# A change to a kernel

A Trainium2 kernel in raw Bass for eight cores. Each change is traced through the code before it is run; then its result is given, and at the end why.

## The inputs

From the reference program:

~~~python
kernel_name = 'mk_prb_d2_jaxref_r8_6cacd9'
~~~

The reference program's inputs, by name, type and shape, before any split over the cores:

~~~text
L0_attn_x: float32 [4, 1024, 128]
L0_attn_lambdas: float32 [6, 1, 1, 128]
L0_attn_k_A: float32 [128, 64]
L0_attn_k_B: float32 [64, 128]
L0_attn_g_A: float32 [128, 128]
L0_attn_g_B: float32 [128, 128]
L0_attn_w_A: float32 [128, 64]
L0_attn_w_B: float32 [64, 128]
L0_attn_w_miu: float32 [1, 1, 128]
L0_attn_a_A: float32 [128, 64]
L0_attn_a_B: float32 [64, 128]
L0_attn_a_time: float32 [1, 1, 128]
L0_attn_x_A: float32 [128, 192]
L0_attn_x_B: float32 [6, 32, 128]
L0_attn_x_miu: float32 [1, 1, 128]
L0_attn_x_time: float32 [2, 64]
L0_attn_gn_gamma: float32 [128]
L0_attn_gn_beta: float32 [128]
L0_attn_rW: float32 [128, 128]
L0_attn_kW: float32 [128, 128]
L0_attn_vW: float32 [128, 128]
L0_attn_oW: float32 [128, 128]
L0_ffn_Wr: float32 [128, 8]
L0_ffn_W1: float32 [8, 128, 192]
L0_ffn_W2: float32 [8, 192, 128]
L0_ffn_W3: float32 [8, 128, 192]
L1_attn_Wq: float32 [128, 128]
L1_attn_Wk: float32 [128, 128]
L1_attn_Wv: float32 [128, 128]
L1_attn_Wo: float32 [128, 128]
L1_ffn_shared_w1: float32 [512, 128]
L1_ffn_shared_w2: float32 [128, 512]
L1_ffn_experts_w1: float32 [8, 512, 128]
L1_ffn_experts_w2: float32 [8, 128, 512]
L1_ffn_gate_w: float32 [8, 128]
~~~

## The kernel

This version passes the check below. Parts that the changes do not touch are left out, as marked.

~~~python
from contextlib import ExitStack
import numpy as np
import concourse.bass as bass
from concourse import mybir
ALU = mybir.AluOpType
ACT = mybir.ActivationFunctionType
AX = mybir.AxisListType
F32 = mybir.dt.float32
F32R = mybir.dt.float32r
BF16 = mybir.dt.bfloat16
I32 = mybir.dt.int32
U32 = mybir.dt.uint32
NCORES = 8
P = 128
NC = 8
NB = NC // 2
TOK = NB * P
FIRST = NB - 1
NFULL = NC - FIRST
FTOK = NFULL * P
LN_EPS = 1e-5
NG = 6
MIXK = 32
LORA = 64
NH = 2
HS = P // NH
NU = NH * NC
GN_EPS = 1e-5 * NH
LEVELS = [1, 2, 4, 8, 16, 32, 64]
HALF = P // 2
MASKED_LEVELS = 5
NE = 8
HID0 = 192
K0 = NE * HID0 // P
PAIR_TILES = 2 * HID0 // P
H1 = 16
D1 = P // H1
WIN = 64
QUAD = 4
VW = D1 + 1
HPG = 32 // D1
NDUOS = NB * H1 // (2 * QUAD)
DUOS = H1 // (2 * QUAD)
MASKED = -1.0e30
NF = NE + 1
K1 = 4
PACKS = {
# ... lines 48 to 54 left out
MIX_A, MIX_B = "wkva", "rg"
WARM = [8, 4]
XD_ON_DVE = [(0, "w"), (0, "v")]
G_NO = {g: n for n, g in enumerate("rwkvag")}
ENDS = [(0, 3), (3, NFULL)]
PARTS = [(0, 3), (3, NFULL)]
PAST_GROUPS = {f"p{h}": [(c, h) for c in range(FIRST)] for h in range(NH)}
FULL_GROUPS = {**{f"c{FIRST}{h}": [(FIRST, h)] for h in range(NH)},
               **{f"c{c}{h}": [(c, h), (c + 1, h)] for h in range(NH) for c in range(NB, NC, 2)}}
GROUPS = {**PAST_GROUPS, **FULL_GROUPS}
TILE_GROUPS = [[g for g in GROUPS if GROUPS[g][0][0] < NB], [g for g in GROUPS if GROUPS[g][0][0] >= NB]]
HEAD_PAIRS = [[tuple(g for g in GROUPS if GROUPS[g][0][0] == c) for c in (0, FIRST)], [tuple(g for g in GROUPS if GROUPS[g][0][0] == c) for c in range(NB, NC, 2)]]
UNIT = {pair: u for u, pair in enumerate(pair for g in GROUPS.values() for pair in g)}
def turned(T):
    return [(u, 1 if u < len(PAST_GROUPS) * FIRST else 3) for u in range(8 * T, 8 * T + 8)]
def units(group):
    first = UNIT[GROUPS[group][0]]
    return slice(first, first + len(GROUPS[group]))
SPLIT_FROM = 3
AHEAD = 2
def split_no(kind, k):
    return 2 * (k - SPLIT_FROM) + (kind == "gate")
KEPT_PARTS = [(0, 0), (0, 1), (1, 0)]
PAUSE = {"grow": 24}
def cost(step):
    kind, arg = step[0], step[1:]
    if kind == "lev":
        return len(GROUPS[arg[1][0]]) * (2 if arg[0] > 1 and arg[1][0] in PAST_GROUPS else 4)
    if kind == "inv":
        return 9
    if kind in ("hid", "gate") and arg[0] >= SPLIT_FROM:
        return 6
    if kind in ("out", "out3"):
        return 14
    if kind in ("miu", "low", "proj", "hid", "gate", "hid3", "gate3", "tok", "turn", "normb"):
        return 16 if kind == "tok" or arg[-1] == "k" and kind == "proj" else 8
    if kind in tuple("XUSY"):
        return {"X": 5, "U": 3, "S": 3, "Y": 7}[kind]
    return 0
def weave(*lists):
    spread = []
    for i, steps in enumerate(lists):
        spans = [PAUSE[s[0]] if s[0] in PAUSE else cost(s) for s in steps]
        at = 0
        for n, s in enumerate(steps):
            at = sum(spans[:n]) + spans[n] / 2 if s[0] not in PAUSE else at
            spread.append((at / sum(spans), i, s))
    return [s for _, _, s in sorted(spread, key=lambda x: x[:2])]
def schedule():
    fill = []
    for j in range(NE // 2):
        for k in range(PAIR_TILES * j, PAIR_TILES * (j + 1)):
            fill += [("hid", k), ("gate", k)]
        fill += [("out", j, half) for half in range(2) if j < NE // 2 - 1]
    fill += [(kind, j) for j in range(K0 // 4) for kind in ("hid3", "gate3")]
    fill += [("out3", half) for half in range(2)]
    fill += [("out", NE // 2 - 1, 0)]
    later = [("out", j, 1) for j in (NE // 2 - 2, NE // 2 - 1)]
    fill = [step for step in fill if step not in later]
    for product in [step for step in fill if step[0] in ("hid", "gate") and step[1] >= SPLIT_FROM]:
        for ahead, part in ((AHEAD + 1, "w_hi"), (AHEAD, "w_lo")):
            at = fill.index(product)
            while ahead:
                at -= 1
                ahead -= fill[at][0] not in ("w_hi", "w_lo")
            fill.insert(at, (part, *product))
    def filler(n):
        taken = []
        while n:
            taken.append(fill.pop(0))
            n -= taken[-1][0] not in ("w_hi", "w_lo")
        return taken
    def inverse(T):
        return [("inv", T, n, k) for n in LEVELS[1:] for k in "VD"]
    def levels(T):
        s = []
        for L in LEVELS:
            if L == LEVELS[0]:
                s += [("lev", 0, pair) for pair in HEAD_PAIRS[T] if pair[0] in FULL_GROUPS]
            s += [("lev", L, pair) for pair in HEAD_PAIRS[T]] + [("grow", L, T)]
        return s
    s = [("stats", 0), ("xnT", 0), ("stats", 1), ("mixin", 0), ("mix", 0), ("xnT", 1), ("miu", 0, "k"), ("mixin", 1),
         ("miu", 0, "w"), ("miu", 0, "a"), ("low", 0, "k"), ("mix", 1), ("miu3", "r"), *filler(1), ("miu", 0, "v"),
         ("low", 0, "w"), *filler(2), ("low", 0, "a"), *filler(2), ("logit0",), ("route0",),
         ("proj", 0, "k"), ("proj", 0, "w"), ("proj", 0, "a"), *filler(1), ("proj", 0, "r"), ("norm", 0), *filler(1),
         ("miu3", "g"), ("miu", 1, "k"), *filler(1), ("normb", 0), ("x_parts",), ("low", 0, "g"), ("miu", 1, "w"),
         ("proj", 0, "v"), *filler(1), ("proj", 0, "g"), ("miu", 1, "a"), *filler(1), ("miu", 1, "r"), *filler(1),
         ("miu", 1, "v"), *filler(1), ("miu", 1, "g")]
    own = [("low", 1, g) for g in "kwag"] + [("proj", 1, "k"), *filler(1), ("proj", 1, "w"), ("proj", 1, "a"), *filler(1), ("norm", 1),
           ("proj", 1, "r"), ("proj", 1, "v"), ("proj", 1, "g")]
    s += weave(levels(0), own + filler(2) + [("normb", 1)])
    s += [("inv0", 0), *filler(2), ("turn", 0), ("tok", 0), *filler(1)]
    s += weave(levels(1), inverse(0), filler(6))
    s += [("inv0", 1), *filler(2), ("turn", 1), ("tok", 1), ("bonus",), *filler(2)]
    s += weave(inverse(1), [(k, c) for c in range(NB) for k in "XUS"], filler(7))
    s += [("Y", FIRST)]
    n = len(fill)
    s += [("X", NB), *filler(n // 4), ("U", NB), *filler(n // 4), ("S", NB), ("Y", NB),
          ("X", NB + 1), *filler(len(fill) // 2), ("U", NB + 1), *filler(len(fill)), ("S", NB + 1), ("Y", NB + 1), ("gn", 0),
          ("X", NB + 2), ("gn_root", 0), later[0], ("U", NB + 2), ("gn_scale", 0), ("S", NB + 2), ("Y", NB + 2),
          ("X", NB + 3), ("f1", 0, 0), ("f1", 0, 1), ("zT", 0), later[1], ("U", NB + 3), ("o", 0), ("ln1", 0), ("ln1_root", 0),
          ("Y", NB + 3), ("ln1_norm", 0), ("gn", 1), ("x1T", 0), ("gn_root", 1), ("gn_scale", 1), ("qk", 0)]
    assert not fill
    att = [("sc", 0)]
    for n in range(NDUOS):
        att += [("pt", n), ("sc", n + 1), ("av", n)] if n < NDUOS - 1 else [("pt", n), ("av", n)]
    own_att = [att[:3 * NDUOS // 2], att[3 * NDUOS // 2:]]
    ends = {0: [("v", 0)], 1: [("zT", 1)], 2: [("logit1", 0), ("o", 1)], 3: [("ln1", 1)], 4: [("route1", 0)], 5: [("ln1_norm", 1)],
            7: [("x1T", 1)], 8: [("qk", 1)], 10: [("v", 1)], 12: [("logit1", 1)], 13: [("route1", 1)]}
    last = [("ctx", 1), ("cT", 1), ("o1", 1)]
    pairs = NF * K1 // 2
    sums = []
    for p in range(2):
        for j in range(pairs + (1 - p)):
            if j < pairs:
                s.append(("h1", p, j))
            if j < pairs and j % 2:
                e = turn1("y1", p, j // 2) + 2
                if e < 2 * NF:
                    s.append(("f1", e // NF, e % NF))
            if j:
                s.append(("hid1", p, j - 1))
            if p and j >= pairs - 4:
                s, sums = s + sums, []
            if j % 2 and j > 1:
                s.append(("y1", p, j // 2 - 1))
                sums.append(("sum1", p, j // 2 - 1))
            if p == 0 and j % 2 == 0:
                s += ends.get(j, [])
            if (p, j) == (0, 5):
                s.append(("ln1_root", 1))
            if own_att[0] or p and own_att[1]:
                s.append(own_att[0 if own_att[0] else 1].pop(0))
            elif p and last and (last[0][0] != "o1" or j % 2 == 0):
                s.append(last.pop(0))
            if (p, j) == (0, pairs):
                s.append(("ctx", 0))
            if (p, j) == (1, 0):
                s += [("y1", 0, NF - 1), ("cT", 0)]
                sums.append(("sum1", 0, NF - 1))
            if not p or j < pairs - 4:
                s, sums = s + sums, []
            if (p, j) == (1, 1):
                s.append(("o1", 0))
            if p == 0 and j % 2:
                s += ends.get(j, [])
    s += [("hid1", 1, pairs - 1), *sums, ("y1", 1, NF - 1), ("sum1", 1, NF - 1)]
    assert not any(own_att) and not last
    return s
def own_chunks(p):
    lo, hi = PARTS[p]
    return max(lo - 1, 0), hi - 1
def turn1(kind, p, n):
    return p * (NF if kind == "y1" else NF * K1 // 2) + n
def banks_of(step):
    kind, arg = step[0], step[1:]
    if kind in ("xnT", "norm", "normb"):
        return [f"{kind}{arg[0]}"]
    if kind == "mix":
        return [f"mixA{arg[0]}", f"mixB{arg[0]}"]
    if kind in ("logit0", "bonus"):
        return [kind]
    if kind == "miu3":
        return [f"miu3{arg[0]}"]
    if kind in ("miu", "low"):
        return [f"{kind}{arg[0]}{arg[1]}"]
    if kind == "proj":
        return [f"{arg[1]}{arg[0]}"]
    if kind == "lev":
        return [f"lev{arg[0]}_{g}" for g in arg[1]]
    if kind == "inv":
        T, n, k = arg
        return [f"inv{T}_{n}{way}" for way in ("VT" if (n, k) == (HALF, "V") else k)]
    if kind == "turn":
        return [f"turn{arg[0]}{q}" for q in range(2)]
    if kind == "tok":
        return [f"ktok{arg[0]}", f"btok{arg[0]}"]
    if kind in tuple("XUSY"):
        return [f"{kind}{arg[0]}"]
    if kind in ("hid", "gate", "hid3", "gate3"):
        return [f"{kind[0]}{3 if kind[-1] == '3' else 0}_{arg[0]}"]
    if kind == "out":
        return [f"y0_{2 * arg[0] + odd}_{arg[1]}" for odd in range(2)]
    if kind == "out3":
        return [f"y3_{odd}_{arg[0]}" for odd in range(2)]
    if kind in ("zT", "o", "x1T", "logit1", "cT", "o1"):
        return [f"{kind}_{arg[0]}"]
    if kind == "qk":
        return [f"{g}_{arg[0]}" for g in ("q1", "k1")]
    if kind == "v":
        return [f"{g}_{arg[0]}" for g in ("v1", "v1p")]
    if kind in ("sc", "pt"):
        return [f"{kind}{arg[0]}_{i}" for i in range(2)]
    if kind == "av":
        return [f"av{p}" for p in range(2) if arg[0] == DUOS * own_chunks(p)[0]]
    if kind in ("h1", "y1"):
        return [f"{kind}_{turn1(*step)}"]
    return []
SECOND_BANKS = {"v1_0": 2, "v1p_0": 3, "zT_1": 4, "logit1_0": 0, "o_1": 7, "x1T_1": 7, "q1_1": 7, "k1_1": 1, "v1_1": 7, "v1p_1": 1, "logit1_1": 1,
                "cT_0": 1, "o1_0": 0, "cT_1": 0, "o1_1": 1}
def psum_plan(steps):
    plan, turn, second = [], 0, False
    for step in steps:
        second = second or step[0] == "h1"
        for name in banks_of(step):
            if name.startswith("sc"):
                bank = int(name[-1])
            elif name.startswith("pt"):
                bank = 2 + int(name[-1])
            elif name.startswith("av"):
                bank = 4
            elif name.startswith("h1_"):
                bank = 5 + int(name[3:]) % 2
            elif name.startswith("y1_"):
                bank = 7
            elif second:
                bank = SECOND_BANKS[name]
            else:
                bank = turn % 8
                turn += 1
            plan.append((name, bank))
    return plan
def build(nc, io, out):
    steps = schedule()
    plan = psum_plan(steps)
    bank_of, turn_of, turns, fill_of, fills_of = {}, {}, [0] * 8, {}, [0] * 8
    for name, b in plan:
        bank_of[name], turn_of[name], fill_of[name] = b, turns[b], fills_of[b]
        turns[b] += 1
        fills_of[b] += not name.startswith("av")
    with ExitStack() as ctx:
        def sb(name, shape, dt=F32):
            return ctx.enter_context(nc.sbuf_tensor(name, shape, dt))
        def sem(name):
            return ctx.enter_context(nc.semaphore(name))
        banks = [ctx.enter_context(nc.psum_tensor(f"bank{b}", [P, 512], F32)) for b in range(8)]
        bank_filled = [sem(f"bank_filled{b}") for b in range(8)]
        bank_taken = [sem(f"bank_taken{b}") for b in range(8)]
        def bank(name):
            return banks[bank_of[name]]
        def wait_free(eng, name):
            if turn_of[name]:
                eng.wait_ge(bank_taken[bank_of[name]], turn_of[name])
        def is_filled(name):
            return bank_filled[bank_of[name]], fill_of[name] + 1
        def is_taken(name):
            return bank_taken[bank_of[name]], turn_of[name] + 1
        def fills(name):
            return bank_filled[bank_of[name]], 1
        def takes(name):
            return bank_taken[bank_of[name]], 1
        def region(name, cols):
            whole, used = sb(name, [P, cols]), [0]
            def cut(*shape, rows=P):
                n = int(np.prod(shape))
                v = whole[0:rows, used[0]:used[0] + n]
                used[0] += n
                assert used[0] <= cols, (name, used[0], cols)
                if len(shape) == 2:
                    v = v.rearrange("p (a b) -> p a b", a=shape[0])
                if len(shape) == 3:
                    v = v.rearrange("p (a b c) -> p a b c", a=shape[0], b=shape[1])
                return v
            return cut
        pack, W = {}, {}
        for name, columns in PACKS.items():
            pack[name] = sb(f"pack_{name}", [P, sum(n for _, _, n in columns)])
            at = 0
            for key, rows_, n in columns:
                W[key] = pack[name][0:rows_, at:at + n]
                at += n
        F1_parts = sb("F1_parts", [P, 2, 2, K1 * P], F32R)
        x1_parts = sb("x1_parts", [P, 2, TOK], F32R)
        W_parts = F1_parts[:].rearrange("p e h c -> p (e h c)").rearrange("p (i h c) -> p i h c", h=2, c=P)
        x0_parts = x1_parts
        experts0 = region("experts0", 2 * NE * HID0 + K0 * P)
        W1, W3, W2 = experts0(NE * HID0), experts0(NE * HID0), experts0(K0, P)
        assert 2 * NE * HID0 + K0 * P == NF * K1 * P
        F2 = W1.tensor[:, 0:NF * K1 * P].rearrange("p (k d) -> p k d", d=P)
        ident = sb("ident", [P, P])
# ... lines 335 to 376 left out
        comb = [sb("comb0", [P, NFULL, NE])]
        neg_max = sb("neg_max", [P, 2, 2, QUAD])
        cut = region("xd_inv", 4 * NC * P)
        xd = cut(4, NC * P)
# ... lines 381 to 390 left out
        def chain_view(*shape):
            nonlocal at
            n = int(np.prod(shape))
            v = mix_tensor[:, at:at + n].rearrange("p (a b) -> p a b", a=shape[0])
            at += n
            assert at <= sum(sizes)
            return v
        k_tok, b_tok = chain_view(NC, P), chain_view(NC, P)
        inv = chain_view(NU // 2, HALF)
        X, U = chain_view(NU, HS), chain_view(NU, HS)
# ... lines 401 to 406 left out
        def F1_of(n0, n1):
            n, whole = K1 * P, mix_tensor if n0 < F1_first else xd_tensor
            first = 0 if n0 < F1_first else F1_first
            return whole[:, (n0 - first) * n:(n1 - first) * n]
# ... lines 411 to 418 left out
        A = cut(NU, 4, P)
        A_tensor, at1 = A.tensor, 0
        def layer1_view(*shape):
            nonlocal at1
            n = int(np.prod(shape))
            v = A_tensor[:, at1:at1 + n]
            at1 += n
            assert at1 <= NU * 4 * P
            if len(shape) == 2:
                v = v.rearrange("p (a b) -> p a b", a=shape[0])
            if len(shape) == 3:
                v = v.rearrange("p (a b c) -> p a b c", a=shape[0], b=shape[1])
            return v
# ... lines 432 to 434 left out
        v1, v1p = layer1_view(NB, H1, VW), layer1_view(NB, H1, VW)
        prob = bk[:].rearrange("p a (i c) -> p a i c", i=2)
        pT = ra[:].rearrange("p a (i c) -> p a i c", i=2)
        ctx1 = layer1_view(NB, P)
        cT = layer1_view(TOK)
        acc1 = layer1_view(NB, P)
        prob_inv = layer1_view(NB, H1)
        comb.append(layer1_view(NB, NE))
        xn = act0[:, 0, :].rearrange("p (b d) -> p b d", b=NB)
        x_in = [sem("x_past_in"), sem("x_own_in")]
# ... lines 445 to 450 left out
        def made(name, k):
            assert k >= 1
            if name not in counts:
                counts[name] = sem(name)
            return counts[name], k
        def makes(name):
            if name not in counts:
                counts[name] = sem(name)
            counted[name] = counted.get(name, 0) + 1
            return counts[name], 1
        def settle(eng):
            eng.sem_inc(settled, 1)
        def cols(b, n=P):
            return slice(b * n, (b + 1) * n)
        def rows(h):
            return slice(h * HS, (h + 1) * HS)
        def tile_cols(T):
            return slice(T * TOK, (T + 1) * TOK)
        def full_cols(T):
            return slice(0, P) if T == 0 else slice(P, FTOK)
        def full_as_window(T):
            return slice(FIRST * P, NB * P) if T == 0 else slice(TOK, 2 * TOK)
        def halves_decay(L, T):
            d = (decay[:] if L == 1 else block_decay[L][:])[:, T * TOK // L:(T + 1) * TOK // L]
            return d.rearrange("p (g h) -> p g h", h=2)
        def halves(t, L):
            return t.rearrange("p (g h t) -> p g h t", h=2, t=L)
        def first(t, L):
            return t.rearrange("p s (g h t) -> p s g h t", h=2, t=L)[:, :, :, 0, :]
        def second(t, L):
            return t.rearrange("p s (g h t) -> p s g h t", h=2, t=L)[:, :, :, 1, :]
        act_half, act_used_by, before = {}, {}, [None, None]
# ... lines 483 to 488 left out
        def key_cols(p):
            b0, b1 = own_chunks(p)
            return (WIN + b0 * P if p else 0), WIN + b1 * P
        def gn_apply(eng, p):
            lo, hi = ENDS[p]
            us, n = slice(2 * lo, 2 * hi), 2 * (hi - lo)
            eng.tensor_tensor(y[:, us], y[:, us], gn_mom[:, us, 0:1].broadcast_to([P, n, HS]), ALU.subtract).then_inc(*makes("y_step"))
        def gn_scale(eng, p):
            lo, hi = ENDS[p]
            us, n = slice(2 * lo, 2 * hi), 2 * (hi - lo)
            eng.wait_ge(*made("gn_scale", p + 1))
            eng.wait_ge(*made("y_step", 3 * p + 1))
            eng.tensor_tensor(y[:, us], y[:, us], gn_rstd[:, us].unsqueeze(2).broadcast_to([P, n, HS]), ALU.mult).then_inc(*makes("y_step"))
            eng.wait_ge(*made("y_step", 3 * p + 2))
            ym = y[:, us].rearrange("p (b h) d -> p b (h d)", h=NH)
            eng.wait_ge(*made("z_add_step", 4))
            eng.tensor_tensor(ym, ym, g_tok[:, lo:hi, :], ALU.mult).then_inc(*makes("y_step"))
            eng.wait_ge(*made("y_step", 3 * p + 3))
            eng.tensor_tensor(ym, ym, z_add[:, lo:hi, :], ALU.add).then_inc(*makes("z_ready"))
        def own_half(h):
            return rows(h), cols(h, HALF)
        W_SLOTS = W_parts.shape[1]
# ... lines 511 to 513 left out
        def _(sp):
# ... lines 515 to 528 left out
            out_chunks = out.rearrange("(c t) d -> t c d", t=P)
            for p, last in ((0, "o1_0"), (1, f"y1_{turn1('y1', 1, NF - 1)}")):
                b = slice(*own_chunks(p))
                sp.wait_ge(*is_taken(last))
# ... lines 533 to 535 left out
        def _(pool):
            n = 0
            def link(ins):
                nonlocal n
                n += 1
                ins.then_inc(const_step, 1)
                pool.wait_ge(const_step, n)
# ... lines 543 to 557 left out
            for m, L in enumerate(LEVELS):
                G = P // (2 * L)
# ... lines 560 to 564 left out
            def second_half_masks():
                for h in range(2):
                    r, at = own_half(h)
                    link(pool.tensor_copy(own_mask[r], level_mask[r, 0:len(LEVELS) - 1, cols(h, HALF // 2)]))
                    link(pool.tensor_copy(own_ident[r], ident[r, at]))
                for m, L in enumerate(LEVELS[:MASKED_LEVELS]):
                    G, v = P // (2 * L), late_mask[:, m, :].rearrange("p (g t) -> p g t", t=L)
                    link(pool.memset(v, 1.0))
                    link(pool.affine_select(out=v, in_=v, compare_op=ALU.is_ge, fill=0.0, base=-L,
                                            pattern=[[-2 * L, G], [0, L]], channel_multiplier=1))
                    link(pool.affine_select(out=v, in_=v, compare_op=ALU.is_ge, fill=0.0, base=2 * L - 1,
                                            pattern=[[2 * L, G], [0, L]], channel_multiplier=-1))
# ... lines 577 to 598 left out
            def step(kind, *arg):
# ... lines 600 to 612 left out
                if kind == "normb":
                    T = arg[0]
# ... lines 615 to 622 left out
                if kind == "grow":
                    L, T = arg
# ... lines 625 to 629 left out
                    G, F = TOK // (2 * L), P // (2 * L)
# ... lines 631 to 660 left out
                if kind == "f1":
# ... lines 662 to 669 left out
                    pool.tensor_tensor(lo, F1_of(n, n + 1), hi, ALU.subtract).then_inc(*makes("F1_split"))
                if kind == "qk" and arg[0] == 0:
                    pool.wait_ge(*is_filled("q1_0"))
                    for v in (v1, v1p):
                        pool.memset(v.rearrange("p b h d -> p (b h) d")[:, :, D1:VW], 1.0).then_inc(*makes("ones_ready"))
                if kind == "inv0":
                    T = arg[0]
# ... lines 677 to 690 left out
        def _(act):
            act.wait_ge(front_consts, 1)
            def bring(function):
                act.activation(table_bait[:], ident[:, 0:1], function)
            bring(ACT.Sqrt)
            def copy(dst, src, name):
                act.wait_ge(*is_filled(name))
                act.activation(dst, src, ACT.Copy).then_inc(*takes(name))
# ... lines 699 to 711 left out
            def step(kind, *arg):
# ... lines 713 to 722 left out
                if kind == "stats":
                    T = arg[0]
                    act.wait_ge(*made("norm_var0", T + 1))
                    act.activation(rstd[:, NB * T:NB * T + NB], rstd[:, NB * T:NB * T + NB], ACT.Sqrt).then_inc(*makes("norm_root0"))
                if kind == "xnT":
                    T = arg[0]
                    copy(xnT[:, 1 + T * TOK:1 + (T + 1) * TOK], bank(f"xnT{T}")[:], f"xnT{T}")
                if kind == "mix":
                    T = arg[0]
# ... lines 732 to 735 left out
                    act.activation(mixB[:, n], bank(f"mixB{T}")[0:2 * MIXK, 0:n.stop - n.start], ACT.Tanh).then_inc(*takes(f"mixB{T}"))
                if kind in ("route0", "route1"):
                    L, p, (b0, b1) = kind[-1], *((arg[0], own_chunks(arg[0])) if arg else (0, (0, NFULL)))
                    act.wait_ge(*made("gap_ready" + L, p + 1))
                    act.activation(top_exp[:, b0:b1], top_gap[:, b0:b1], ACT.Exp).then_inc(*makes("top_exp" + L))
                if kind == "low":
                    T, g = arg
# ... lines 743 to 746 left out
                if kind == "proj":
# ... lines 748 to 752 left out
                    if g == "w":
                        act.activation(decay[:, at], bank(name)[:], ACT.Sigmoid, bias=W["w_miu"]).then_inc(*takes(name))
                    if g == "k":
                        act.activation(k_raw[:, at], bank(name)[:], ACT.Copy)
                        act.activation(k_sq[:, at], bank(name)[:], ACT.Square).then_inc(*takes(name))
                    if g == "a":
                        act.activation(bk[:, 1, at], bank(name)[:], ACT.Sigmoid, bias=W["a_time"]).then_inc(*takes(name))
                    if g == "v":
                        act.activation(v_tok[:, NB * T:NB * T + NB, :].rearrange("p b d -> p (b d)"), bank(name)[:], ACT.Copy).then_inc(*takes(name))
# ... lines 762 to 765 left out
                if kind == "norm":
                    T = arg[0]
# ... lines 768 to 771 left out
                if kind == "normb":
                    T = arg[0]
# ... lines 774 to 778 left out
                if kind == "inv" and arg[2] == "V":
                    T, n, _ = arg
                    us, r = slice(8 * T, 8 * T + 8), slice(0, HALF if n == HALF else P)
                    copy(V[r, us, :].rearrange("p u t -> p (u t)"), bank(f"inv{T}_{n}V")[r, :], f"inv{T}_{n}V")
                    if n == HALF:
                        act.wait_ge(*is_taken(f"inv{T}_{n // 2}D"))
                        act.wait_ge(*made(f"inv_whole{T}", 1))
                        for h in range(2):
                            r, at = own_half(h)
                            act.activation(invT[r, us, at], own[r, us, :], ACT.Copy).then_inc(*makes(f"inv_whole{T}"))
                if kind == "turn":
                    T = arg[0]
                    act.wait_ge(*made("inv_base", 2 * (T + 1)))
                    for q in range(2):
                        name = f"turn{T}{q}"
                        act.wait_ge(*is_filled(name))
                        for i, (u, which) in enumerate(turned(T)[4 * q:4 * q + 4]):
                            ins = act.activation(A[:, u, which, :], bank(name)[:, cols(i)], ACT.Copy)
                        ins.then_inc(*takes(name))
                if kind == "tok":
                    T = arg[0]
                    copy(k_tok[:, NB * T:NB * T + NB, :].rearrange("p b d -> p (b d)"), bank(f"ktok{T}")[:], f"ktok{T}")
                    copy(b_tok[:, NB * T:NB * T + NB, :].rearrange("p b d -> p (b d)"), bank(f"btok{T}")[:], f"btok{T}")
                if kind == "bonus":
                    copy(bonus[:], bank("bonus")[:, 0:NH * NFULL], "bonus")
                if kind in ("X", "U"):
                    c = arg[0]
                    dst = (X if kind == "X" else U)[:, 2 * c:2 * c + 2, :].rearrange("p u d -> p (u d)")
                    copy(dst, bank(f"{kind}{c}")[:, 0:P], f"{kind}{c}")
                if kind == "Y":
                    f = arg[0] - FIRST
                    copy(y[:, 2 * f:2 * f + 2, :].rearrange("p u d -> p (u d)"), bank(f"Y{arg[0]}")[:, 0:P], f"Y{arg[0]}")
                if kind in ("hid", "hid3"):
                    k = arg[0]
                    name = f"h{'3' if kind == 'hid3' else '0'}_{k}"
                    act.wait_ge(*is_filled(name))
                    if act_used_by[name]:
                        act.wait_ge(*is_taken(act_used_by[name]))
                    act.activation(act0[:, act_half[name], :], bank(name)[:], ACT.Silu).then_inc(*takes(name))
                if kind == "gn" and arg[0] == 0:
                    bring(ACT.Sqrt)
                if kind == "gn_root":
                    lo, hi = ENDS[arg[0]]
                    act.wait_ge(*made("gn_var", arg[0] + 1))
                    act.activation(gn_rstd[:, 2 * lo:2 * hi], gn_rstd[:, 2 * lo:2 * hi], ACT.Sqrt).then_inc(*makes("gn_root"))
                    if arg[0] == len(ENDS) - 1:
                        bring(ACT.Exp)
                if kind == "zT":
                    lo, hi = ENDS[arg[0]]
                    copy(zT[:, lo * P:hi * P], bank(f"zT_{arg[0]}")[:, 0:(hi - lo) * P], f"zT_{arg[0]}")
                if kind == "ln1_root":
                    lo, hi = ENDS[arg[0]]
                    act.wait_ge(*made("norm_var1", arg[0] + 1))
                    act.activation(rstd[:, lo:hi], rstd[:, lo:hi], ACT.Sqrt).then_inc(*makes("norm_root1"))
                if kind == "x1T":
                    lo, hi = PARTS[arg[0]]
                    skip = P - WIN if lo == 0 else 0
                    b0, b1 = own_chunks(arg[0])
                    act.wait_ge(*is_filled(split_names[-1]))
                    act.wait_ge(*is_filled(f"x1T_{arg[0]}"))
                    act.activation(x1_parts[:, 0, b0 * P:b1 * P], bank(f"x1T_{arg[0]}")[:, (1 + b0 - lo) * P:(hi - lo) * P], ACT.Copy).then_inc(*makes("x1_rounded"))
                    copy(x1nT[:, lo * P + skip - (P - WIN):hi * P - (P - WIN)], bank(f"x1T_{arg[0]}")[:, skip:(hi - lo) * P], f"x1T_{arg[0]}")
                if kind == "qk":
                    p = arg[0]
                    b0, b1 = own_chunks(p)
                    n = (b1 - b0) * P
                    act.wait_ge(*made("attention_consts", 1))
                    act.wait_ge(*is_filled(f"q1_{p}"))
                    src = bank(f"q1_{p}")[:, 0:n].rearrange("p (w t) -> p w t", t=WIN)
                    for j in range(HPG):
                        ins = act.activation(q1[:, 2 * b0:2 * b1, j // 2, cols(j % 2, WIN)], src, ACT.Copy, scale=group_head[:, j:j + 1])
                    ins.then_inc(*takes(f"q1_{p}"))
                    k0, k1 = key_cols(p)
                    copy(kT1[:, k0:k1], bank(f"k1_{p}")[:, 0:k1 - k0], f"k1_{p}")
                if kind == "v":
                    p = arg[0]
                    b0, b1 = own_chunks(p)
                    n = (b1 - b0) * P
                    for v, name in ((v1, f"v1_{p}"), (v1p, f"v1p_{p}")):
                        copy(v[:, b0:b1].rearrange("p b h d -> p (b h) d")[:, :, 0:D1], bank(name)[:, 0:n].rearrange("p (h d) -> p h d", d=D1), name)
                if kind == "sc":
                    n = arg[0]
                    if n == 0:
                        act.wait_ge(*is_filled(f"Y{NC - 1}"))
                    for i in range(2):
                        act.wait_ge(*made("neg_max_ready", 2 * n + i + 1))
                        if n >= 2:
                            act.wait_ge(*is_filled(f"pt{n - 2}_{i}"))
                        for u in range(QUAD):
                            ins = act.activation(prob[:, n % 2, i, cols(u)], bank(f"sc{n}_{i}")[:, cols(u)], ACT.Exp, bias=neg_max[:, n % 2, i, u:u + 1])
                        ins.then_inc(*takes(f"sc{n}_{i}"))
                if kind == "h1":
                    i = turn1(kind, *arg)
                    act.wait_ge(*is_filled(f"h1_{i}"))
                    if i >= 2:
                        act.wait_ge(*is_taken(f"h1_{i - 2}"))
                    act.activation(act0[:, i % 2, :], bank(f"h1_{i}")[:], ACT.Tanh, scale=0.5).then_inc(*makes("tanh_done"))
                if kind == "cT":
                    b0, b1 = own_chunks(arg[0])
                    copy(cT[:, b0 * P:b1 * P], bank(f"cT_{arg[0]}")[:, 0:(b1 - b0) * P], f"cT_{arg[0]}")
            for s in steps:
                step(*s)
        @block.vector
        def _(dve):
            dve.wait_ge(front_consts, 1)
            def norm_stats(layer, src, lo, hi):
                for b in range(lo, hi):
                    dve.bn_stats(stats[:, b, :], src(b)).then_inc(*makes(f"norm_stats{layer}"))
                for b in range(lo, hi):
                    dve.wait_ge(*made(f"norm_stats{layer}", b + 1))
                    settle(dve)
                    dve.bn_aggr(moments[:, b, :], stats[:, b, :]).then_inc(*makes(f"norm_moments{layer}"))
                dve.wait_ge(*made(f"norm_moments{layer}", hi))
                dve.tensor_scalar(rstd[:, lo:hi], moments[:, lo:hi, 1], LN_EPS, None, ALU.add).then_inc(*makes(f"norm_var{layer}"))
            def norm_apply(layer, src, dst, lo, hi, turn, ready):
                dve.wait_ge(*made(f"norm_root{layer}", turn))
                dve.reciprocal(rstd[:, lo:hi], rstd[:, lo:hi]).then_inc(*makes(f"norm_rstd{layer}"))
                dve.wait_ge(*made(f"norm_rstd{layer}", turn))
                for b in range(lo, hi):
                    dve.tensor_scalar(dst(b), src(b), moments[:, b, 0:1], rstd[:, b:b + 1], ALU.subtract, ALU.mult).then_inc(*makes(ready))
            def largest(name, layer, p, b0, b1):
                L, nb, b = str(layer), b1 - b0, slice(b0, b1)
                dve.wait_ge(*is_filled(name))
                dve.tensor_copy(logits[:, b], bank(name)[:, 0:nb * NE].rearrange("p (b e) -> p b e", b=nb)).then_inc(*takes(name))
                dve.wait_ge(*is_taken(name))
                settle(dve)
                for i in range(b0, b1):
                    ins = dve.max(top[:, i, :], logits[:, i, :])
                ins.then_inc(*makes("top_ready" + L))
                dve.wait_ge(*made("top_ready" + L, 3 * p + 1))
                settle(dve)
                for i in range(b0, b1):
                    ins = dve.max_index(top_at[:, i, :], top[:, i, :], logits[:, i, :])
                ins.then_inc(*makes("top_ready" + L))
                dve.tensor_tensor(top_gap[:, b], top[:, b, 1], top[:, b, 0], ALU.subtract).then_inc(*makes("gap_ready" + L))
                dve.wait_ge(*made("top_ready" + L, 3 * p + 2))
                dve.tensor_copy(top_atf[:, b], top_at[:, b]).then_inc(*makes("top_ready" + L))
            def route(layer, p, b0, b1):
                L, nb, b = str(layer), b1 - b0, slice(b0, b1)
                dve.wait_ge(*made("top_exp" + L, p + 1))
                dve.tensor_scalar(top_sum[:, b], top_exp[:, b], 1.0, 1.0 + layer, ALU.add, ALU.mult).then_inc(*makes("top_w_step" + L))
                dve.wait_ge(*made("top_w_step" + L, 3 * p + 1))
                dve.reciprocal(top_w[:, 0, b], top_sum[:, b]).then_inc(*makes("top_w_step" + L))
                dve.wait_ge(*made("top_w_step" + L, 3 * p + 2))
                dve.tensor_tensor(top_w[:, 1, b], top_w[:, 0, b], top_exp[:, b], ALU.mult).then_inc(*makes("top_w_step" + L))
                dve.wait_ge(*made("top_ready" + L, 3 * p + 3))
                for j in range(2):
                    ins = dve.tensor_tensor(hot[:, j, b], expert_no[:].unsqueeze(1).broadcast_to([P, nb, NE]),
                                            top_atf[:, b, j:j + 1].broadcast_to([P, nb, NE]), ALU.is_equal)
                ins.then_inc(*makes("hot_step" + L))
                dve.wait_ge(*made("hot_step" + L, 2 * p + 1))
                dve.wait_ge(*made("top_w_step" + L, 3 * p + 3))
                for j in range(2):
                    ins = dve.tensor_tensor(hot[:, j, b], hot[:, j, b], top_w[:, j, b].unsqueeze(2).broadcast_to([P, nb, NE]), ALU.mult)
                ins.then_inc(*makes("hot_step" + L))
                dve.wait_ge(*made("hot_step" + L, 2 * p + 2))
                dve.tensor_tensor(comb[layer][:, b], hot[:, 0, b], hot[:, 1, b], ALU.add).then_inc(*makes("comb_ready" + L))
            def early_level(L, g):
                m, name, u = LEVELS.index(L) if L else 0, f"lev{L}_{g}", units(g)
                dve.wait_ge(consts, 1)
                dve.wait_ge(*is_filled(name))
                if L == 0:
                    dst = A[:, u].rearrange("p u (q s) t -> p (u q) s t", s=2)[:, :, 0, :]
                    n = dst.shape[1]
                    mask = ident[:].bitcast(I32).unsqueeze(1).broadcast_to([P, n, P])
                    src = bank(name)[:, 0:n * P].rearrange("p (s t) -> p s t", s=n)
                elif g in PAST_GROUPS:
                    n = 2 * len(GROUPS[g])
                    mask = late_mask[:, m, :].bitcast(I32).rearrange("p (g t) -> p g t", t=L).unsqueeze(1)
                    dst = A[:, u].rearrange("p u (q s) (g h t) -> p u q s g h t", s=2, h=2, t=L)[:, :, :, 1, :, 0, :]
                    src = bank(name)[:, 0:n * HALF].rearrange("p (u q g t) -> p u q g t", q=2, g=P // (2 * L), t=L)
# ... lines 950 to 969 left out
            def step(kind, *arg):
# ... lines 971 to 981 left out
                if kind == "stats":
                    T = arg[0]
                    dve.wait_ge(x_in[T], 16)
                    norm_stats(0, lambda b: x_tile[:, b, :], NB * T, NB * T + NB)
                if kind == "xnT":
                    T = arg[0]
# ... lines 988 to 990 left out
                if kind == "mixin":
                    T = arg[0]
# ... lines 993 to 1002 left out
                if kind == "route0":
                    route(0, 0, 0, NFULL)
                if kind == "logit1":
                    largest(f"logit1_{arg[0]}", 1, arg[0], *own_chunks(arg[0]))
                if kind == "route1":
                    route(1, arg[0], *own_chunks(arg[0]))
                if kind == "miu":
# ... lines 1010 to 1022 left out
                if kind == "proj" and arg[1] == "w":
                    T = arg[0]
                    dve.wait_ge(*is_taken(f"w{T}"))
                    dve.tensor_scalar(decay[:, tile_cols(T)], decay[:, tile_cols(T)], 2.0 ** -115, float(np.exp(-0.5)), ALU.max, ALU.mult).then_inc(*makes("decay_ready"))
                if kind == "norm":
                    T = arg[0]
# ... lines 1029 to 1036 left out
                if kind == "normb":
                    T = arg[0]
# ... lines 1039 to 1051 left out
                if kind == "grow":
                    L, T = arg
# ... lines 1054 to 1062 left out
                if kind == "inv0":
                    T = arg[0]
# ... lines 1065 to 1195 left out
                if kind == "ln1_norm":
                    p = arg[0]
                    lo, hi = ENDS[p]
                    norm_apply(1, lambda b: acc0[:, b, :], lambda b: x1n[:, b, :], lo, hi, p + 1, "x1n_ready")
                if kind == "x1T":
                    b0, b1 = own_chunks(arg[0])
                    dve.wait_ge(*made("x1_rounded", arg[0] + 1))
                    dve.wait_ge(*is_taken(f"x1T_{arg[0]}"))
                    dve.tensor_tensor(x1_parts[:, 1, b0 * P:b1 * P], x1nT[:, WIN + b0 * P:WIN + b1 * P], x1_parts[:, 0, b0 * P:b1 * P],
                                      ALU.subtract).then_inc(*makes("x1_split"))
                if kind == "sc":
                    n = arg[0]
                    for i in range(2):
                        dve.wait_ge(*is_filled(f"sc{n}_{i}"))
                        if n >= 2:
                            dve.wait_ge(*is_taken(f"sc{n - 2}_{i}"))
                        dve.tensor_reduce(neg_max[:, n % 2, i, :], bank(f"sc{n}_{i}")[:].rearrange("p (u s) -> p u s", u=QUAD),
                                          AX.X, ALU.max, negate=True).then_inc(*makes("neg_max_ready"))
                if kind == "pt":
                    n = arg[0]
                    if n == 0:
# ... lines 1217 to 1219 left out
                    for i in range(2):
                        dve.wait_ge(*is_filled(f"pt{n}_{i}"))
                        dve.tensor_copy(pT[:, n % 2, i, :], bank(f"pt{n}_{i}")[:]).then_inc(*takes(f"pt{n}_{i}"))
                if kind == "hid1":
                    p, j = arg
# ... lines 1225 to 1247 left out
                if kind == "ctx":
                    p = arg[0]
                    b0, b1 = own_chunks(p)
                    av = bank(f"av{p}")[:, 0:(b1 - b0) * H1 * VW].rearrange("p (h d) -> p h d", d=VW)
                    inv_sum = prob_inv[:, b0:b1, :].rearrange("p b h -> p (b h)").unsqueeze(2)
                    dve.wait_ge(*made("av_done", DUOS * b1))
                    dve.reciprocal(inv_sum, av[:, :, D1:VW]).then_inc(*makes("prob_inv_ready"))
                    dve.wait_ge(*made("prob_inv_ready", p + 1))
                    dve.tensor_tensor(ctx1[:, b0:b1, :].rearrange("p b (h d) -> p (b h) d", d=D1), av[:, :, 0:D1],
                                      inv_sum.broadcast_to([P, (b1 - b0) * H1, D1]), ALU.mult).then_inc(*takes(f"av{p}"))
                if kind == "o1":
                    p = arg[0]
# ... lines 1260 to 1267 left out
        def _(pe):
            pe.wait_ge(front_consts, 1)
            def mm(dst, lhsT, rhs, start=True, stop=True, onto=False):
                return pe.matmul(dst, lhsT, rhs, start=start, stop=stop, skip_group_check=onto)
            def keep_warm(n):
                for _ in range(n):
                    mm(banks[7][:, 0:P], ident[:], ident[:])
            keep_warm(WARM[0])
            def step(kind, *arg):
                if kind == "xnT":
                    T = arg[0]
# ... lines 1279 to 1283 left out
                if kind == "mix":
                    T = arg[0]
# ... lines 1286 to 1344 left out
                if kind == "norm":
                    T = arg[0]
# ... lines 1347 to 1352 left out
                if kind == "normb":
                    T = arg[0]
# ... lines 1355 to 1357 left out
                if kind == "lev":
                    L, pair = arg
                    T = 0 if pair[0] in TILE_GROUPS[0] else 1
# ... lines 1361 to 1384 left out
                if kind == "turn":
                    T = arg[0]
# ... lines 1387 to 1426 left out
                if kind == "tok":
                    T = arg[0]
# ... lines 1429 to 1509 left out
                    def product(odd, i, k, lo, hi, **flags):
                        tile0 = PAIR_TILES * pairs[i]
                        lhsT = hid3[lo:hi, tile0 + k, :] if of_past else hid[lo:hi, arg[0] % 2, k, cols(2 * half + i)]
                        return mm(bank(names[odd])[:, cols(i)], lhsT, W2[lo:hi, tile0 + k, :], onto=True, **flags)
# ... lines 1514 to 1531 left out
                if kind == "o":
# ... lines 1533 to 1538 left out
                    ins.then_inc(*fills(f"o_{p}"))
                if kind == "x1T":
                    p = arg[0]
                    lo, hi = PARTS[p]
# ... lines 1543 to 1546 left out
                    ins.then_inc(*fills(f"x1T_{p}"))
                if kind == "logit1":
                    p = arg[0]
                    b0, b1 = own_chunks(p)
# ... lines 1551 to 1555 left out
                    ins.then_inc(*fills(f"logit1_{p}"))
                if kind == "qk":
                    p = arg[0]
                    b0, b1 = own_chunks(p)
# ... lines 1560 to 1566 left out
                if kind == "v":
                    p = arg[0]
                    b0, b1 = own_chunks(p)
                    for name, shift in ((f"v1_{p}", WIN), (f"v1p_{p}", 0)):
# ... lines 1571 to 1573 left out
                        ins.then_inc(*fills(name))
                if kind == "sc":
                    n = arg[0]
                    b, part = n // DUOS, 0 if n // DUOS < own_chunks(0)[1] else 1
# ... lines 1578 to 1581 left out
                    for i in range(2):
                        wait_free(pe, f"sc{n}_{i}")
                        mm(bank(f"sc{n}_{i}")[:], fold[:], mask[:].rearrange("p w s -> p (w s)").unsqueeze(1).broadcast_to([P, 2, 2 * P]))
                    for u in range(QUAD):
                        p, w = u // 2, u % 2
                        for i in range(2):
                            r = cols(2 * (n % DUOS) + i, 32)
                            ins = mm(bank(f"sc{n}_{i}")[:, cols(u)], q1[r, 2 * b + w, p, :], kT1[r, b * P + WIN * w:(b + 1) * P + WIN * w],
                                     start=False, onto=True)
                            if u == QUAD - 1:
                                ins.then_inc(*fills(f"sc{n}_{i}"))
                if kind == "pt":
                    n = arg[0]
                    for i in range(2):
                        pe.wait_ge(*is_taken(f"sc{n}_{i}"))
                        wait_free(pe, f"pt{n}_{i}")
                        for u in range(QUAD):
                            ins = pe.transpose(bank(f"pt{n}_{i}")[:, cols(u)], prob[:, n % 2, i, cols(u)], ident[:])
                        ins.then_inc(*fills(f"pt{n}_{i}"))
                if kind == "av":
                    n = arg[0]
                    b, part = n // DUOS, 0 if n // DUOS < own_chunks(0)[1] else 1
                    b0 = own_chunks(part)[0]
                    if n == DUOS * b0:
                        wait_free(pe, f"av{part}")
                        pe.wait_ge(*made("ones_ready", 2))
                    pe.wait_ge(*is_taken(f"v1p_{part}"))
                    for i in range(2):
                        pe.wait_ge(*is_taken(f"pt{n}_{i}"))
                        for p in range(2):
                            for j in range(2):
                                head = QUAD * (2 * (n % DUOS) + i) + 2 * p + j
                                for w, values in ((0, v1p), (1, v1)):
                                    turned_p = pT[:, n % 2, i, cols(2 * p + w)]
                                    ins = mm(bank(f"av{part}")[cols(w, WIN), cols(H1 * (b - b0) + head, VW)], turned_p[:, cols(j, WIN)], values[:, b, head, :])
                    ins.then_inc(*makes("av_done"))
                if kind == "h1":
# ... lines 1619 to 1642 left out
                if kind == "cT":
                    p = arg[0]
                    b0, b1 = own_chunks(p)
                    pe.wait_ge(*is_taken(f"av{p}"))
                    wait_free(pe, f"cT_{p}")
                    for b in range(b0, b1):
# ... lines 1649 to 1660 left out
def kernel(**inputs):
# ... lines 1662 to 1670 left out
    def own_rows(g):
        group = MIX_A if g in MIX_A else MIX_B
        i, m = group.index(g), mixes.index(G_NO[g])
        wide = np.zeros((len(group) * MIXK, P), np.float32)
        wide[i * MIXK:(i + 1) * MIXK] = x_B[m * MIXK:(m + 1) * MIXK]
        return wide
# ... lines 1677 to 1684 left out
    def packed(name, **more):
        got = {**named, **more}
        return np.concatenate([np.concatenate([got[k], np.zeros((P - r, n), np.float32)]) if r < P else got[k]
                               for k, r, n in PACKS[name]], axis=1)
# ... lines 1689 to 1697 left out
    for core in range(NCORES):
# ... lines 1699 to 1701 left out
        laid = {"x": window, "pack_attn": packed("attn", halo=halo), **shared}
        maps.append({f"in_{n}": np.ascontiguousarray(v) for n, v in laid.items()})
    nc = _bacc.Bacc("TRN2", target_bir_lowering=False, num_devices=NCORES)
    io = {n.removeprefix("in_"): nc.dram_tensor(n, v.shape, mybir.dt.from_np(v.dtype), kind="ExternalInput").ap()
          for n, v in maps[0].items()}
    out = nc.dram_tensor("out", (TOK, P), F32, kind="ExternalOutput").ap()
# ... lines 1708 to 1711 left out
~~~

## The check

Each version is built for the chip and then run in the instruction-level simulator with its race detector on. The run must end, and the outputs must be finite and agree with the reference within bounds. A version can fail by a data race, a semaphore race, a deadlock, NaN or inf, wrong values, a read of memory that it has not written, or a refusal by the build. The simulator fills memory that was never written with NaN and refuses most reads of bytes that still belong to an earlier tile. The race detector takes semaphore waits and drains, with what follows from them, as order. Queue order serves between TensorE's matmuls and transposes, except in the row-tile case below; on another engine it does not order a compute instruction's write after an earlier compute instruction's read, whatever the distance. It also counts as data races, when nothing orders them, two engines on one PSUM bank and 32-partition quadrant, reads included; two matmuls from different row tiles of one tiling mode into one bank and quadrant; and two Pool instructions in which different Q7 cores both read or both write the same 16 partitions, the cores being counted from each operand's start partition. A wait on an engine's compute instruction covers its earlier compute instructions. Most reads of SBUF or PSUM bytes last written under another tensor's name are refused, padding included.

## Change 1, to the kernel above

~~~diff
--- before.py
+++ after.py
@@ -155,12 +155,13 @@
           ("X", NB + 3), ("f1", 0, 0), ("f1", 0, 1), ("zT", 0), later[1], ("U", NB + 3), ("o", 0), ("ln1", 0), ("ln1_root", 0),
           ("Y", NB + 3), ("ln1_norm", 0), ("gn", 1), ("x1T", 0), ("gn_root", 1), ("gn_scale", 1), ("qk", 0)]
     assert not fill
-    att = [("sc", 0)]
+    att = []
     for n in range(NDUOS):
-        att += [("pt", n), ("sc", n + 1), ("av", n)] if n < NDUOS - 1 else [("pt", n), ("av", n)]
-    own_att = [att[:3 * NDUOS // 2], att[3 * NDUOS // 2:]]
+        att += [[("sc", n), ("exp", n, 0)], [("exp", n, 1)] + [("av", n - 1)] * (n > 0), [("pt", n)]]
+    att.append([("av", NDUOS - 1)])
+    own_att = [att[:3 * (NDUOS // 2 + 1)], att[3 * (NDUOS // 2 + 1):]]
     ends = {0: [("v", 0)], 1: [("zT", 1)], 2: [("logit1", 0), ("o", 1)], 3: [("ln1", 1)], 4: [("route1", 0)], 5: [("ln1_norm", 1)],
-            7: [("x1T", 1)], 8: [("qk", 1)], 10: [("v", 1)], 12: [("logit1", 1)], 13: [("route1", 1)]}
+            9: [("x1T", 1)], 11: [("qk", 1)], 13: [("v", 1)], 15: [("logit1", 1)], 16: [("route1", 1)]}
     last = [("ctx", 1), ("cT", 1), ("o1", 1)]
     pairs = NF * K1 // 2
     sums = []
@@ -184,7 +185,7 @@
             if (p, j) == (0, 5):
                 s.append(("ln1_root", 1))
             if own_att[0] or p and own_att[1]:
-                s.append(own_att[0 if own_att[0] else 1].pop(0))
+                s += own_att[0 if own_att[0] else 1].pop(0)
             elif p and last and (last[0][0] != "o1" or j % 2 == 0):
                 s.append(last.pop(0))
             if (p, j) == (0, pairs):
@@ -250,7 +251,7 @@
     if kind in ("h1", "y1"):
         return [f"{kind}_{turn1(*step)}"]
     return []
-SECOND_BANKS = {"v1_0": 2, "v1p_0": 3, "zT_1": 4, "logit1_0": 0, "o_1": 7, "x1T_1": 7, "q1_1": 7, "k1_1": 1, "v1_1": 7, "v1p_1": 1, "logit1_1": 1,
+SECOND_BANKS = {"v1_0": 2, "v1p_0": 3, "zT_1": 4, "logit1_0": 0, "o_1": 7, "x1T_1": 7, "q1_1": 7, "k1_1": 2, "v1_1": 7, "v1p_1": 3, "logit1_1": 2,
                 "cT_0": 1, "o1_0": 0, "cT_1": 0, "o1_1": 1}
 def psum_plan(steps):
     plan, turn, second = [], 0, False
@@ -856,17 +857,16 @@
                     n = (b1 - b0) * P
                     for v, name in ((v1, f"v1_{p}"), (v1p, f"v1p_{p}")):
                         copy(v[:, b0:b1].rearrange("p b h d -> p (b h) d")[:, :, 0:D1], bank(name)[:, 0:n].rearrange("p (h d) -> p h d", d=D1), name)
-                if kind == "sc":
-                    n = arg[0]
+                if kind == "exp":
+                    n, i = arg
                     if n == 0:
                         act.wait_ge(*is_filled(f"Y{NC - 1}"))
-                    for i in range(2):
-                        act.wait_ge(*made("neg_max_ready", 2 * n + i + 1))
-                        if n >= 2:
-                            act.wait_ge(*is_filled(f"pt{n - 2}_{i}"))
-                        for u in range(QUAD):
-                            ins = act.activation(prob[:, n % 2, i, cols(u)], bank(f"sc{n}_{i}")[:, cols(u)], ACT.Exp, bias=neg_max[:, n % 2, i, u:u + 1])
-                        ins.then_inc(*takes(f"sc{n}_{i}"))
+                    act.wait_ge(*made("neg_max_ready", 2 * n + i + 1))
+                    if n >= 2:
+                        act.wait_ge(*is_filled(f"pt{n - 2}_{i}"))
+                    for u in range(QUAD):
+                        ins = act.activation(prob[:, n % 2, i, cols(u)], bank(f"sc{n}_{i}")[:, cols(u)], ACT.Exp, bias=neg_max[:, n % 2, i, u:u + 1])
+                    ins.then_inc(*takes(f"sc{n}_{i}"))
                 if kind == "h1":
                     i = turn1(kind, *arg)
                     act.wait_ge(*is_filled(f"h1_{i}"))
~~~

### Trace

1. The hunks in order.
   - `schedule`: `att` becomes a list of short lists, with new `("exp", n, i)` steps. `own_att` splits at `3 * (NDUOS // 2 + 1)`. The second-half `ends` move from 7, 8, 10, 12, 13 to 9, 11, 13, 15, 16.
   - Main loop: `s += ...pop(0)` splices a whole list in place of one step.
   - `SECOND_BANKS`: `k1_1` goes from bank 1 to 2, `v1p_1` from 1 to 3, `logit1_1` from 1 to 2. `cT_0` stays on 1.
   - ScalarE: the branch for `"sc"` becomes one for `"exp"`, doing one `i` per step. It touches `prob`, `neg_max` and `takes(sc{n}_{i})`.

2. Constants. NB=4, H1=16 and QUAD=4 give NDUOS=8 and DUOS=2. NF*K1//2 gives pairs=18. `own_chunks(0)`=(0,2) and `own_chunks(1)`=(2,4). The new `att` has 8*3+1=25 lists. The split is at 3*(4+1)=15, so `own_att[0]` holds all of n=0..4 and `own_att[1]` starts with `[("sc",5),("exp",5,0)]`.

3. Placement for p=0. sc n and exp(n,0) fall at j=3n, exp(n,1) and av(n-1) at j=3n+1, and pt n at j=3n+2. The middle trip n=2 gives sc2 at j=6, exp(2,1) and av1 at j=7, pt2 at j=8. The last is pt4 at j=14. For p=1, sc5 is at j=0, exp(5,1) and av4 at j=1, pt5 at j=2, and av7 at j=9. Then ctx1 is at 10, cT1 at 11, and o1 at 12, which is even.

4. Does `ctx 0` still get its count? It sits at (0,18) and waits `made("av_done", DUOS * b1)` = 4. av0..av3 are issued at j=4, 7, 10, 13, so the fourth increment comes earlier in the schedule. This wait is met.

5. Does part 1 of q/k/v arrive in time? x1T_1 comes at the end of j=9, after `ln1_norm 1` at j=5. qk 1 is at the end of j=11, and sc4, the first reader with b=2, is at j=12. v 1 is at the end of j=13. av4, the first to use chunk 2, is at (1,1) and waits `is_taken(f"v1p_{part}")`. The unprinted waits before sc are not judged. The producers do precede the consumers in step order.

6. Bank turns on the changed banks during p=0.
   - Bank 2: v1_0 (j0), pt0 (j2), pt1 (j5), pt2 (j8), pt3 (j11), k1_1 (end of j11), pt4 (j14), logit1_1 (end of j15).
   - Bank 3: v1p_0, pt0..pt3, v1p_1 (end of j13), pt4.
   - Each entry's take belongs to a step at or before the next fill. For instance, pt3 is taken by `dve.tensor_copy(pT...)` in its own step ahead of qk.
   - Bank 7 alternates: y1 3 then x1T_1 in j9, y1 4 then q1_1 in j11, y1 5 then v1_1 in j13. In p=0 the `sums` are appended ahead of the odd `ends`, so the y1 takes also precede. These banks hold together.

7. Exp hazards. `prob[:, n % 2, i]` is rewritten for n>=2 only after `is_filled(f"pt{n - 2}_{i}")`. `neg_max[:, n % 2, i]` is rewritten by VectorE after `is_taken(f"sc{n - 2}_{i}")`, which the last of the four exps increments. The exp read waits for `neg_max_ready` 2n+i+1, and VectorE still produces these in the order i=0, 1 per n. The bank is free of VectorE by then, because that increment rides on the reduce itself. The operands are the same instruction as before, so legality is unaltered.

8. The split raises a new question: between `("exp", n, 0)` and `("exp", n, 1)`, bank 1 stays full with sc{n}_1. Does any step placed between them need bank 1, or bank 0 at the wrong moment? For n=0 the gap holds v0's neighbours, h1 and hid1. logit1_0 on bank 0 comes at j2, after both exps. For n=1 the gap holds h1_4 on bank 5, besides ln1 1 and route1 0, neither of which has a bank. For n=2 it holds h1_7, hid1 and y1 2. For n=3 it holds h1_10 on bank 5 and x1T_1 on bank 7. For n=4 it holds h1, hid1 and y1 5. None of these uses bank 1.

9. For n=5 the gap spans the end of (1,0) and the start of (1,1). The step order in (1,0) is h1(1,0), then the pop giving `("sc",5), ("exp",5,0)`. Then comes `if (p, j) == (1, 0): s += [("y1", 0, NF - 1), ("cT", 0)]`. The `exp(5,1)` step is popped only in (1,1). `SECOND_BANKS["cT_0"]` is 1, and sc5_1 is also bank 1 through `bank = int(name[-1])`. In the plan, cT_0 therefore directly follows sc5_1 on bank 1.

10. TensorE at cT_0. It runs `wait_free(pe, f"cT_{p}")`, which is `wait_ge(bank_taken[1], turn_of["cT_0"])`. The turn counts every earlier occupant, sc5_1 included. The only take of sc5_1 is `ins.then_inc(*takes(f"sc{n}_{i}"))` in the ScalarE branch for exp(5,1). One increment is missing until that step has run.

11. ScalarE at cT_0. `for s in steps: step(*s)` emits in step order, so after exp(5,0) the next relevant branch is `copy(cT[...], bank(f"cT_{arg[0]}")..., ...)`. Its first line is `act.wait_ge(*is_filled(name))`. That value is fill_of+1 on bank 1, one more than sc5_1's fill reaches. Only TensorE's cT_0 transposes supply it, and they sit behind the wait of step 10. ScalarE cannot reach exp(5,1).

12. Can another increment satisfy either wait? `bank_taken[1]` gets one increment per occupant, and later occupants (sc6_1 onward) are filled after cT_0 on TensorE. `bank_filled[1]` likewise gets nothing more, as TensorE is stopped. The overview in the Trainium skill ("Trainium Architecture — The Big Picture") states that each engine has its own instruction stream and the engines synchronise only through semaphores, so nothing else breaks the cycle. In the version before, (1,0) popped av3, and sc4 had been taken on both banks back in p=0.

13. Remaining places. cT_1 at (1,11) is on bank 0, after sc7_0 at (1,6) and exp(7,0), and o1_1 follows at (1,12) on bank 1. o1_0 on bank 0 at (1,1) comes after exp(5,0), so it would be free. On banks 0 and 1, only cT_0 lands inside a gap.

14. Weighing. No printed line shows an unordered access before this point, and the moved banks and ends are consistent. The cycle is certain on every schedule: TensorE's cT_0 waits for ScalarE's exp(5,1), which is queued behind ScalarE's copy of cT_0, which waits for TensorE's cT_0. The forecast is a deadlock in the second half of the layer-1 schedule.

Verdict before the run: it deadlocks (chance of passing: 3 in 100).

### Result

The version deadlocked.

~~~text
DeadlockException: Deadlock detected!
simulate(): machine quiescent with 10 timeline(s) still parked — deadlock:
  Core 0: PE waits for ACT, ACT waits for PE.
  Core 0: PE is stuck at I-4447 (Matmult, kernel.py:1649): bank_taken1 (Sem109) is 33 and must be >= 34. ACT I-987 (Activation, kernel.py:699) would add 1, but ACT is stuck at it; 4 more instructions would add to it.
  Core 0: ACT is stuck at I-987 (Activation, kernel.py:699): bank_filled1 (Sem101) is 34 and must be >= 35. PE I-4448 (Matmult, kernel.py:1649) would add 1, but comes 1 instruction after I-4447, where PE is stuck; 3 more instructions would add to it.
  Core 0: DVE is stuck at I-2229 (EventSemaphore, just before kernel.py:1263): bank_filled0 (Sem100) is 35 and must be >= 36. PE I-4482 (Matmult, kernel.py:1271) would add 1, but comes 29 instructions after I-4447, where PE is stuck; 3 more instructions would add to it.
  Core 0: SP is stuck at I-70 (DMACopy, kernel.py:534): bank_taken0 (Sem108) is 35 and must be >= 36. ACT I-1008 (Activation, kernel.py:868) would add 1, but comes 16 instructions after I-987, where ACT is stuck; 3 more instructions would add to it.
  Core 0: PL is stuck at I-442 (EventSemaphore, just before kernel.py:669): bank_filled6 (Sem106) is 37 and must be >= 38. PE I-4457 (Matmult, kernel.py:1271) would add 1, but comes 8 instructions aft
~~~

## Trying a fix

Steps 9 to 11 found this fault. PE I-4447 needs bank_taken1 at 34 but sees 33, because the take of sc5_1 in exp(5,1) is missing. ACT I-987, the copy of cT_0, needs bank_filled1 at 35. The repair must put cT_0 on a bank already taken; bank 0 is, by exp(5,0).

~~~diff
--- before.py
+++ after.py
@@ -253,5 +253,5 @@
     return []
 SECOND_BANKS = {"v1_0": 2, "v1p_0": 3, "zT_1": 4, "logit1_0": 0, "o_1": 7, "x1T_1": 7, "q1_1": 7, "k1_1": 2, "v1_1": 7, "v1p_1": 3, "logit1_1": 2,
-                "cT_0": 1, "o1_0": 0, "cT_1": 0, "o1_1": 1}
+                "cT_0": 0, "o1_0": 0, "cT_1": 0, "o1_1": 1}
 def psum_plan(steps):
     plan, turn, second = [], 0, False
~~~

On bank 0, cT_0 follows sc5_0, whose take is in exp(5,0), ahead of the cT_0 copy on ScalarE. o1_0 then follows cT_0 on that bank and needs its copied data anyway. `build` recounts turns and fills from the plan, so sc6_0 waits for o1_0. No other listed bank falls inside a split pair. The remaining risk is a hidden fault later in the second half, or in a left-out wait; it looks small. Chance of passing: 90 in 100.

The patched version passed the check.

The pass confirms that bank 0 frees cT_0 without exp(5,1); the patched version was not run on a chip. It cures the fault and keeps the split. cT_0 now waits for exp(5,0), an order that bank 3, last used by pt4_1, would spare it. That o1_0 "needs its copied data anyway" rests on left-out lines. The moved banks and `ends` were not tested alone. The "must" of the try is too strong: placing the step of cT_0 after exp(5,1) would also break this cycle (not run). Its sentence that no other listed bank falls inside a split pair does not hold for bank 7, since x1T_1 lies inside the pair of n=3.

## Why change 1 failed

A wait that only a later step of the same engine can satisfy must not hold up an earlier step of that engine. The rule comes from the code, in which each compute engine walks `steps` in order and `wait_free` counts every earlier occupant of the bank. Before the change one ScalarE step took both sc banks, so no other step could fall between the takes. A chip would hang too (not run): the semaphore cycle does not depend on timing.

The trace in hindsight. The forecast was right. Steps 9 to 11 decided it, and the run bears out their cycle. Step 12 rightly rules out any other increment, since the remaining ones lie behind the two stuck instructions. Step 5 left the unprinted waits before sc unjudged; the deadlock does not show them sound, but the pass of the patched version does for the simulator.

To carry over. When one engine's step is split so that a PSUM bank is released in a later trip, list every step that comes between the two parts and check that none waits for that bank while the releasing engine, before the releasing part, needs that step or anything queued behind it.
